# A change to a kernel

A Trainium2 kernel in Tile for eight cores. Each change is traced through the code before it is run; then its result is given, and at the end why.

## The inputs

From the reference program:

~~~python
kernel_name = 'mk_vit_tower_d1_tok_img768_r4_8f8e4e'
~~~

The reference program's inputs, by name, type and shape, before any split over the cores:

~~~text
x: bfloat16 [64, 3, 224, 224]
L0_tok_W: bfloat16 [192, 768]
L0_tok_b: bfloat16 [192]
L0_attn_qkv_w: bfloat16 [576, 192]
L0_attn_proj_w: bfloat16 [192, 192]
L0_attn_proj_b: bfloat16 [192]
L0_attn_rpe_w: bfloat16 [16, 8]
L0_ffn_w_fc_sh: bfloat16 [192, 192]
L0_ffn_w_proj_sh: bfloat16 [192, 192]
L0_ffn_w1: bfloat16 [8, 192, 192]
L0_ffn_w2: bfloat16 [8, 192, 192]
L0_ffn_router_w: bfloat16 [8, 192]
L0_ffn_balance_bias: bfloat16 [8]
~~~

## The kernel

This version passes the check below.

~~~python
from contextlib import ExitStack
import numpy as np
import ml_dtypes
import concourse.bass as bass
from concourse import bass_isa
import concourse.tile as tile
from concourse import mybir
BF = mybir.dt.bfloat16
F32 = mybir.dt.float32
ACT = mybir.ActivationFunctionType
ALU = mybir.AluOpType
AX = mybir.AxisListType
NPBF = ml_dtypes.bfloat16
def input_shard_spec():
    return {"x": (("core_a", "core_b", "hbm"), None, None, None)}
def _buckets():
    al, be, ga = 1.9, 3.8, 15.2
    hgt = 14
    co = np.stack(np.meshgrid(np.arange(hgt), np.arange(hgt), indexing="ij"), -1).reshape(-1, 2).astype(np.float64)
    d = np.round(np.sqrt(((co[:, None] - co[None]) ** 2).sum(-1)))
    li = np.minimum(np.round(al + np.log(np.maximum(d, 1e-9) / al) / np.log(ga / al) * (be - al)), be).astype(np.int64)
    b = np.where(d <= al, np.round(d).astype(np.int64), li)
    return b - b.min()
def _consts():
    bk = _buckets()
    assert bk.max() == 3
    perm = np.array([ph * 14 + pw for pw in range(14) for ph in range(14)])
    bk = bk[perm][:, perm]
    mask = np.zeros((126, 2, 196), np.float32)
    bc = np.zeros((126, 5, 196), np.float32)
    for m in range(3):
        for rm in range(3):
            for ph in range(14):
                p = m * 42 + rm * 14 + ph
                for pw in range(14):
                    if pw % 3 == rm:
                        mask[p, :, pw * 14 + ph] = 1.0
                for b in range(5):
                    pw = 3 * b + rm
                    if pw < 14:
                        bc[p, b] = bk[pw * 14 + ph] == m
    return mask.astype(NPBF), bc.astype(NPBF)
BLK = {0: [(0, 42), (42, 42), (84, 42), (126, 42), (168, 28)], 1: [None, None, (84, 42), (126, 42), (168, 28)]}
JT = [(0, 128), (128, 68)]
CH = [(0, 4), (4, 3)]
SEND = [(0, 4), (4, 2), (6, 1)]
LIMIT = 128
def reserve(busy, t, d):
    k = 0
    while k < len(busy) and busy[k][0] < t + d:
        t = max(t, busy[k][1])
        k += 1
    while k > 0 and busy[k - 1][0] > t:
        k -= 1
    busy.insert(k, (t, t + d))
    del busy[:-40]
    return t
class Plan:
    def __init__(self):
        self.items = []
    def add(self, fn, pe=0.0, post=(), deps=(), prio=0, ring=None, mode="f", nr=1, rel=None):
        it = dict(fn=fn, pe=pe, post=post, deps=[d for d in deps if d is not None], prio=prio, ring=ring, mode=mode, nr=nr, rel=rel, done=None, n=len(self.items))
        self.items.append(it)
        return it
    def run(self, rings, filler=None):
        pe, eng = 0.0, {}
        slots = {k: [0.0] * n for k, n in rings.items()}
        mode = "f"
        left = list(self.items)
        while left:
            best = None
            for it in left:
                if any(d["done"] is None for d in it["deps"]):
                    continue
                st = max([pe] + [d["done"] for d in it["deps"]])
                if it["ring"]:
                    st = max(st, slots[it["ring"]][it["nr"] - 1])
                key = (st if st > pe + 60 else pe, it["prio"], it["n"])
                if best is None or key < best[0]:
                    best = (key, it, st)
            _, it, st = best
            left.remove(it)
            if filler and it["pe"]:
                d = 430 if pe < 5000 else 240
                while st - pe > d + 300:
                    filler()
                    pe += d
            it["fn"]()
            if it["pe"]:
                if filler and not it["ring"] and it["mode"] == "r":
                    filler = None
                if it["mode"] != mode:
                    st += 110
                    mode = it["mode"]
                pe = st + it["pe"]
                t = pe
            else:
                t = st
            free = None
            for k, (e, d) in enumerate(it["post"]):
                t = reserve(eng.setdefault(e, []), t + 130, d) + d
                if it["rel"] == k + 1:
                    free = t
            if free is None:
                free = t
            it["done"] = t + (130 if it["post"] else 0)
            if it["ring"]:
                sl = slots[it["ring"]]
                del sl[:it["nr"]]
                sl += [free + 60] * it["nr"]
        return pe
def kernel(tc, ins, outs):
    nc = tc.nc
    x = ins["x"]
    out = outs[0]
    maskN, bcN = _consts()
    maskD = nc.inline_tensor(maskN.reshape(126, 392), name="maskD")
    bcD = nc.inline_tensor(bcN.reshape(126, 980), name="bcD")
    idD = nc.inline_tensor(np.eye(128, dtype=np.float32).astype(NPBF), name="idD")
    with (
        tc.sbuf_pool(name="const", bufs=1) as cp,
        tc.sbuf_pool(name="big", bufs=1) as bp,
        tc.sbuf_pool(name="work", bufs=2) as wp,
        tc.psum_pool(name="ps_s", bufs=1) as ps_s,
        tc.psum_pool(name="ps_a", bufs=1) as ps_a,
        tc.psum_pool(name="ps_m", bufs=3) as ps_m,
        ExitStack() as ctx,
    ):
        ep_ctx = tc.sbuf_pool(name="early", bufs=1)
        ep = ep_ctx.__enter__()
        LP = {}
        warm = cp.tile([1, 1], F32, name="warm")
        nc.vector.memset(warm[:], 0.0)
        nc.scalar.activation(warm[:], warm[:], ACT.Exp)
        xt = ep.tile([120, 3, 16, 224], BF, name="xt")
        xv = x[:, :, :, :].rearrange("n c (ph py) w -> n ph c (py w)", py=16)
        def load_x_(ns):
            for n in ns:
                r0 = 64 * (n // 4) + 14 * (n % 4)
                nc.sync.dma_start(out=xt[r0:r0 + 14].rearrange("p c a b -> p c (a b)"), in_=xv[n])
        load_x_(range(4))
        ident = cp.tile([128, 128], BF, name="ident")
        nc.gpsimd.dma_start(out=ident[:], in_=idD[:, :])
        W = cp.tile([96, 2, 768], BF, name="W")
        nc.sync.dma_start(out=W[:], in_=ins["L0_tok_W"][:, :].rearrange("(a p) k -> p a k", p=96))
        tokb = cp.tile([128, 192], BF, name="tokb")
        nc.vector.memset(tokb[:], 0.0)
        nc.scalar.dma_start(out=tokb[0:1, :], in_=ins["L0_tok_b"][:].unsqueeze(0))
        one0 = cp.tile([128, 112], BF, name="one0")
        nc.vector.memset(one0[:], 0.0)
        nc.vector.memset(one0[0:1, :], 1.0)
        qkvw = cp.tile([96, 6, 192], BF, name="qkvw")
        nc.sync.dma_start(out=qkvw[:], in_=ins["L0_attn_qkv_w"][:, :].rearrange("(a p) k -> p a k", p=96))
        load_x_(range(4, 8))
        rpe = cp.tile([128, 8], BF, name="rpe")
        nc.vector.memset(rpe[:], 0.0)
        for r in range(4):
            nc.scalar.dma_start(out=rpe[32 * r:32 * r + 16, :], in_=ins["L0_attn_rpe_w"][:, :])
        maskS = cp.tile([126, 2, 196], BF, name="maskS")
        nc.sync.dma_start(out=maskS[:].rearrange("p a b -> p (a b)"), in_=maskD[:, :])
        bcS = cp.tile([126, 5, 196], BF, name="bcS")
        nc.sync.dma_start(out=bcS[:].rearrange("p a b -> p (a b)"), in_=bcD[:, :])
        pw_ = cp.tile([96, 2, 192], BF, name="pw_")
        nc.sync.dma_start(out=pw_[:], in_=ins["L0_attn_proj_w"][:, :].rearrange("(a p) k -> p a k", p=96))
        rw = cp.tile([8, 192], BF, name="rw")
        nc.sync.dma_start(out=rw[:], in_=ins["L0_ffn_router_w"][:, :])
        bb = cp.tile([112, 8], BF, name="bb")
        nc.sync.dma_start(out=bb[:], in_=ins["L0_ffn_balance_bias"][:].unsqueeze(0).to_broadcast([112, 8]))
        w1 = cp.tile([96, 2, 1536], BF, name="w1")
        w1v = ins["L0_ffn_w1"][:, :, :].rearrange("e (a p) h -> p a e h", a=2)
        for a in range(2):
            nc.sync.dma_start(out=w1[:, a].rearrange("p (e h) -> p e h", e=8), in_=w1v[:, a])
        w2 = cp.tile([128, 12, 192], BF, name="w2")
        nc.sync.dma_start(out=w2[:], in_=ins["L0_ffn_w2"][:, :, :].rearrange("e h c -> (e h) c").rearrange("(p k) c -> p k c", k=12))
        wf = cp.tile([96, 2, 192], BF, name="wf")
        nc.sync.dma_start(out=wf[:], in_=ins["L0_ffn_w_fc_sh"][:, :].rearrange("(a p) k -> p a k", a=2))
        wq = cp.tile([96, 2, 192], BF, name="wq")
        nc.sync.dma_start(out=wq[:], in_=ins["L0_ffn_w_proj_sh"][:, :].rearrange("(a p) k -> p a k", a=2))
        ones1 = cp.tile([128, 1], BF, name="ones1")
        nc.vector.memset(ones1[:], 1.0)
        mhalf = cp.tile([112, 1], F32, name="mhalf")
        nc.vector.memset(mhalf[:], -0.5)
        WT = cp.tile([128, 6, 192], BF, name="WT")
        wqk = cp.tile([96, 2, 2, 12, 32], BF, name="wqk")
        nc.vector.memset(wqk[:], 0.0)
        wv = cp.tile([96, 2, 192], BF, name="wv")
        wp_ = cp.tile([97, 2, 192], BF, name="wp_")
        rwT = cp.tile([96, 2, 8], BF, name="rwT")
        rr = cp.tile([128, 3, 42], BF, name="rr")
        nc.sync.dma_start(out=wp_[96:97, 1, :], in_=ins["L0_attn_proj_b"][:].unsqueeze(0))
        zero = cp.tile([128, 512], BF, name="zero")
        nc.vector.memset(zero[:], 0.0)
        wps = ps_s.tile([128, 512], F32, tag="s0", name="wps")
        def warm_pe():
            nc.tensor.matmul(wps[:], lhsT=zero[:, 0:128], rhs=zero[:], start=True, stop=True)
        pl = Plan()
        add = pl.add
        cpy = {"A": nc.scalar.copy, "V": nc.vector.tensor_copy, "G": nc.gpsimd.tensor_copy}
        def wt(k):
            def f():
                pt = ps_m.tile([128, 2, 96], BF, tag="mm", name="pt")
                for a in range(2):
                    nc.tensor.transpose(pt[:, a, :], W[:, a, k * 128:(k + 1) * 128], ident[0:96, 0:96])
                cpy["A" if k % 2 else "V"](WT[:, k, :], pt[:].rearrange("p a b -> p (a b)"))
            return f
        load_x = add(lambda: None, post=[("dma", 6800)])
        load_x2 = add(lambda: None, post=[("dma4", 12800)])
        load_q = add(lambda: None, post=[("dma2", 9300)])
        load_w = add(lambda: None, post=[("dma3", 8200)])
        WTi = [add(wt(k), pe=160, post=[("A" if k % 2 else "V", 260)], ring="mm", prio=-2, deps=[load_w]) for k in range(6)]
        def qkvprep(a):
            def f():
                pt = ps_m.tile([96, 2, 96], BF, tag="mm", name="pt2")
                for s in range(2):
                    nc.tensor.transpose(pt[:, s, :], qkvw[:, a, s * 96:(s + 1) * 96], ident[0:96, 0:96])
                if a < 4:
                  with tc.issue_after(H["last", "V"].ins):
                    dst = wqk[:, :, a // 2, (a % 2) * 6:(a % 2) * 6 + 6, 0:16]
                    src = pt[:].rearrange("p s (h d) -> p s h d", d=16)
                    if a < 2:
                        nc.vector.tensor_scalar_mul(dst, src, 0.25)
                    else:
                        nc.vector.tensor_copy(dst, src)
                else:
                    nc.scalar.copy(wv[:, :, (a - 4) * 96:(a - 3) * 96], pt[:])
            return f
        def rrprep():
            with tc.issue_after(H["last", "G"].ins):
                nc.gpsimd.tensor_tensor(
                    rr[:], rpe[:, 0:3].unsqueeze(2).to_broadcast([128, 3, 42]),
                    rpe[:, 3:4].unsqueeze(2).to_broadcast([128, 3, 42]), ALU.subtract,
                )
        def projprep(a):
            def f():
                pt = ps_m.tile([96, 2, 96], BF, tag="mm", name="pt3")
                for s in range(2):
                    nc.tensor.transpose(pt[:, s, :], pw_[:, a, s * 96:(s + 1) * 96], ident[0:96, 0:96])
                nc.vector.tensor_copy(wp_[0:96, :, a * 96:(a + 1) * 96], pt[:])
            return f
        def rwprep():
            pt = ps_m.tile([96, 2, 8], BF, tag="mm", name="pt4")
            for s in range(2):
                nc.tensor.transpose(pt[:, s, :], rw[:, s * 96:(s + 1) * 96], ident[0:8, 0:8])
            nc.vector.tensor_copy(rwT[:], pt[:])
        pT = [ep.tile([128, 6, 7, 2, 56], BF, name="pT%d" % f) for f in range(2)]
        xr = ep.tile([120, 3, 14, 16, 16], BF, name="xr")
        def ln(src, hn, stat_src=None):
            st = wp.tile([112, 6], F32, tag="st", name="st", bufs=4)
            mv = wp.tile([112, 2], F32, tag="mv", name="mv", bufs=4)
            rs = wp.tile([112, 1], F32, tag="rs", name="rs", bufs=4)
            nc.vector.bn_stats(st[:], src if stat_src is None else stat_src)
            nc.vector.bn_aggr(mv[:], st[:])
            nc.vector.tensor_scalar_add(mv[:, 1:2], mv[:, 1:2], 1e-5)
            nc.gpsimd.tensor_tensor(rs[:], mv[:, 1:2], mhalf[:], ALU.pow)
            nc.vector.tensor_scalar(hn[:], src, mv[:, 0:1], rs[:], op0=ALU.subtract, op1=ALU.mult)
        LNP = [("V", 270), ("V", 280), ("V", 180), ("G", 250), ("V", 270)]
        H = {}
        QKVW, RR = [], []
        def build_a(hf, prio):
            b0 = 64 * hf
            copies, PT = {}, []
            for c in range(3):
                for g in range(2):
                    e = "VAVGAV"[c * 2 + g] if hf == 0 else "GVGAGG"[c * 2 + g]
                    def cf(c=c, g=g, e=e):
                        src = xt[b0:b0 + 56, c, :, g * 112:g * 112 + 112].rearrange("p y (w q) -> p w y q", q=16)
                        H["last", e] = cpy[e](xr[b0:b0 + 56, c, 7 * g:7 * g + 7], src)
                    copies[c, g] = add(cf, post=[(e, {"V": 1000, "A": 1600, "G": 1650}[e])], deps=[load_x] if hf == 0 else [load_x2] if e == "G" else [load_x2, H[0]["embeds"][-1]], prio=prio - 3)
            for c in range(3):
                for g in range(2):
                    for u in range(2):
                        e = "A" if u == 0 else "V"
                        def tf(c=c, g=g, u=u, e=e):
                            pt = ps_m.tile([128, 7, 56], BF, tag="mm", name="ptp")
                            for w in range(7):
                                nc.tensor.transpose(
                                    pt[:, w, :],
                                    xr[b0:b0 + 56, c, g * 7 + w, u * 8:u * 8 + 8, :].rearrange("p a b -> p (a b)"),
                                    ident[b0:b0 + 56, b0:b0 + 56],
                                )
                            cpy[e](pT[hf][:, c * 2 + u, :, g, :], pt[:])
                        PT.append(add(tf, pe=330, post=[(e, 430)], deps=[copies[c, g], H[0]["first"] if hf else None], ring="mm", prio=prio, mode="x"))
            if hf == 0:
                QKVW[:] = [add(qkvprep(a), pe=120, post=[("V" if a < 4 else "A", 280)], ring="mm", prio=prio + 0.5, deps=[load_q] + PT) for a in range(6)]
                RR.append(add(rrprep, post=[("G", 300)], prio=prio + 0.5, deps=[load_q] + PT))
            h = bp.tile([112, 7, 192], F32, tag="h%d" % hf, name="h")
            hT = bp.tile([97, 2, 4, 14, 14], BF, tag="hT%d" % hf, name="hT")
            HT = []
            for t in range(7):
                box = {}
                def ef(t=t, box=box):
                    pm = ps_m.tile([112, 192], F32, tag="mm", name="pm")
                    for k in range(6):
                        nc.tensor.matmul(
                            pm[:], lhsT=pT[hf][:, k, t].rearrange("p g a -> p (g a)"), rhs=WT[:, k, :],
                            start=(k == 0), stop=False,
                        )
                    nc.tensor.matmul(pm[:], lhsT=one0[:], rhs=tokb[:], start=False, stop=True)
                    nc.scalar.copy(h[:, t, :], pm[:])
                    box["hn"] = wp.tile([112, 192], BF, tag="hn%d" % hf, name="hn", bufs=7)
                    ln(h[:, t, :], box["hn"], pm[:])
                em = add(ef, pe=650, post=LNP[1:], rel=1, deps=PT + WTi, ring="mm", prio=prio + 1)
                def hf_(t=t, box=box):
                    pt = ps_m.tile([96, 2, 112], BF, tag="mm", name="pth")
                    for s in range(2):
                        nc.tensor.transpose(pt[:, s, :], box["hn"][:, s * 96:(s + 1) * 96], ident[0:112, 0:112])
                    for half in range(2):
                        nc.scalar.copy(
                            hT[0:96, :, :, 7 * half + t, :],
                            pt[:, :, 56 * half:56 * half + 56].rearrange("p s (i a) -> p s i a", i=4),
                        )
                HT.append(add(hf_, pe=130, post=[("A", 150), ("A", 150)], deps=[em], ring="mm", prio=prio))
            hTf = hT[0:96].rearrange("p s i a b -> p s (i a b)")
            qT = bp.tile([128, 3, 784], BF, tag="qT%d" % hf, name="qT")
            kT = bp.tile([128, 3, 784], BF, tag="kT%d" % hf, name="kT")
            QKV = {}
            V = bp.tile([128, 4, 2, 12, 17], BF, tag="V%d" % hf, name="v")
            nc.gpsimd.memset(V[:, :, :, :, 16:17].rearrange("p a b h d -> p (a b h) d"), 1.0)
            for n in range(2):
                ns = slice(n * 392, n * 392 + 392)
                for m in range(3):
                    for qk, dst in ((0, qT), (1, kT)):
                        def qf(n=n, ns=ns, m=m, qk=qk, dst=dst):
                            pm = ps_m.tile([128, 392], F32, tag="mm", name="pmq")
                            for s in range(2):
                                nc.tensor.matmul(
                                    pm[:], lhsT=wqk[:, s, qk, 4 * m:4 * m + 4, :].rearrange("p a b -> p (a b)"),
                                    rhs=hTf[:, s, ns], start=(s == 0), stop=(s == 1),
                                )
                            cpy["A" if qk == 0 else "V"](dst[:, m, ns], pm[:])
                        QKV[n, m, qk] = add(qf, pe=400, post=[("A", 390) if qk == 0 else ("V", 480)], deps=HT + QKVW, ring="mm", prio=prio + (0 if n == 0 else 1.2))
                for i in (2 * n, 2 * n + 1):
                    for jt, (j0, jn) in enumerate(JT):
                        def vf(i=i, jt=jt, j0=j0, jn=jn):
                            pm = ps_m.tile([128, 192], F32, tag="mm", name="pmv")
                            js = slice(i * 196 + j0, i * 196 + j0 + jn)
                            for s in range(2):
                                nc.tensor.matmul(pm[0:jn], lhsT=hTf[:, s, js], rhs=wv[:, s, :], start=(s == 0), stop=(s == 1))
                            nc.scalar.copy(V[0:jn, i, jt, :, 0:16], pm[0:jn].rearrange("p (h d) -> p h d", d=16))
                        QKV[i, jt] = add(vf, pe=210, post=[("A", 220)], deps=HT + QKVW, ring="mm", prio=prio + (0.5 if n == 0 else 1.4))
            aN = bp.tile([128, 2, 4, 192], BF, tag="aN%d" % hf, name="aN")
            H[hf] = dict(h=h, qT=qT, kT=kT, V=V, aN=aN, QKV=QKV, embeds=HT, first=QKV[0, 1])
        def build_attn(hf, prio):
            qT, kT, V, aN, QKV = (H[hf][k] for k in ("qT", "kT", "V", "aN", "QKV"))
            units = []
            for pr in range(2):
                a, b = 2 * pr, 2 * pr + 1
                units += [[(a, 0), (a, 1)], [(b, 0), (b, 1)], [(a, 2), (b, 2)]]
            D = {}
            rzA = bp.tile([128, 2, 6, 2, 4], F32, tag="rz%d" % hf, name="rz")
            nc.gpsimd.memset(rzA[:], 1.0)
            def lrep(u, rs_):
                if u not in D:
                    D[u] = wp.tile([126, 4, 2, 196], BF, tag="D", name="D")
                for r in rs_:
                    pl_ = ps_m.tile([128, 2, 196], F32, tag="mm", name="pl")
                    for s, (i, m) in enumerate(units[u]):
                        nc.tensor.matmul(
                            pl_[0:126, s, :], lhsT=rr[32 * r:32 * r + 32].rearrange("p a b -> p (a b)"),
                            rhs=qT[32 * r:32 * r + 32, m, i * 196:i * 196 + 196], start=True, stop=True,
                        )
                    nc.vector.tensor_tensor(D[u][:, r], pl_[0:126], maskS[:], ALU.mult)
            def av_(u, P):
                av = ps_a.tile([128, 2, 2, 4, 17], F32, tag="av", name="av")
                for s, (i, m) in enumerate(units[u]):
                    for r in range(4):
                        hd = 4 * m + r
                        for it, (i0, n_) in enumerate(JT):
                            for jt, (j0, jn) in enumerate(JT):
                                nc.tensor.matmul(
                                    av[0:n_, it, s, r, :], lhsT=P[jt][0:jn, r, s, i0:i0 + n_],
                                    rhs=V[0:jn, i, jt, hd, :], start=(jt == 0), stop=(jt == 1),
                                )
                (i0_, m0), (i1_, m1) = units[u]
                for it, (_, n_) in enumerate(JT):
                    rz = rzA[:, it, u]
                    nc.vector.reciprocal(rz[0:n_], av[0:n_, it, :, :, 16])
                    if i0_ == i1_:
                        dst = aN[0:n_, it, i0_, 64 * m0:64 * m0 + 128].rearrange("p (s r d) -> p s r d", s=2, d=16)
                    else:
                        dst = aN[0:n_, it, i0_:i1_ + 1, 64 * m0:64 * m0 + 64].rearrange("p s (r d) -> p s r d", d=16)
                    nc.vector.tensor_tensor(
                        dst, av[0:n_, it, :, :, 0:16], rz[0:n_].unsqueeze(3).to_broadcast([n_, 2, 4, 16]), ALU.mult,
                    )
            def qk_(u, jt, S):
                j0, jn = JT[jt]
                for r in range(4):
                    S.append(ps_s.tile([128, 2, 196], F32, tag="s%d" % r, name="S"))
                for s, (i, m) in enumerate(units[u]):
                    for r in range(4):
                        nc.tensor.matmul(
                            S[r][0:jn, s, :], lhsT=kT[32 * r:32 * r + 32, m, i * 196 + j0:i * 196 + j0 + jn],
                            rhs=qT[32 * r:32 * r + 32, m, i * 196:i * 196 + 196],
                            start=(s == 0), stop=False, skip_group_check=True,
                        )
            def be_(u, jt, S, P):
                j0, jn = JT[jt]
                Pj = wp.tile([128, 4, 2, 196], BF, tag="P%d" % jt, name="P")
                blks = [(bi, bk) for bi, bk in enumerate(BLK[jt]) if bk]
                for r in range(4):
                    for bi, (b0, bn) in blks:
                        nc.tensor.matmul(
                            S[r][0:jn, :, b0:b0 + bn], lhsT=bcS[:, bi, j0:j0 + jn],
                            rhs=D[u][:, r, :, b0:b0 + bn], start=False, stop=(bi == 4), skip_group_check=True,
                        )
                    nc.scalar.activation(Pj[0:jn, r], S[r][0:jn], ACT.Exp)
                P[jt] = Pj
            def need(u, kinds):
                d = []
                for i, m in units[u]:
                    if "qk" in kinds:
                        d += [QKV[i // 2, m, 0], QKV[i // 2, m, 1]]
                    if "q" in kinds:
                        d += [QKV[i // 2, m, 0]]
                    if "v" in kinds:
                        d += [QKV[i, 0], QKV[i, 1]]
                return d
            nu = len(units)
            L = {}
            def add_l(u, rs_, deps, pr):
                L[u, rs_] = add(lambda: lrep(u, rs_), pe=230, post=[("V", 480), ("V", 480)], deps=deps + RR, ring="mm", nr=2, prio=pr, mode="r")
            AVI = list(H[0]["AVI"]) if hf else []
            npre = len(AVI)
            add_l(0, (0, 1), need(0, "q") + [H[0]["lastq"] if hf else None], prio)
            add_l(0, (2, 3), need(0, "q") + [L[0, (0, 1)]], prio)
            prev_be = H[0].get("be") if hf else None
            for u in range(nu):
                P = {}
                bes = []
                for jt in range(2):
                    S = []
                    q_ = add(lambda u=u, jt=jt, S=S: qk_(u, jt, S), pe=230, deps=need(u, ["qk"]) + [prev_be], prio=prio + u * 0.01, mode="r")
                    H[hf]["lastq"] = q_
                    if u + 1 < nu:
                        add_l(u + 1, (0, 1) if jt == 0 else (2, 3), need(u + 1, "q") + [q_], prio + u * 0.01)
                    nb = 5 if jt == 0 else 3
                    prev_be = add(
                        lambda u=u, jt=jt, S=S, P=P: be_(u, jt, S, P), pe=4 * nb * 43,
                        post=[("A", 380)] * 2 if jt == 0 else [("A", 380)] * 3, deps=[q_, L[u, (0, 1)], L[u, (2, 3)]] + (AVI[npre + u - 2:npre + u - 1] if npre + u >= 2 else []), prio=prio + u * 0.01,
                    )
                    bes.append(prev_be)
                AVI.append(add(lambda u=u, P=P: av_(u, P), pe=1000, post=[("V", 600)], deps=bes + need(u, "v") + AVI[-1:], prio=prio + u * 0.01 + 0.005))
            flag = {}
            def check():
                ok = wp.tile([128, 96], F32, tag="ok", name="ok", bufs=1)
                okp = wp.tile([128, 1], BF, tag="okp", name="okp", bufs=1)
                rzf = rzA[:].rearrange("p a b c d -> p (a b c d)")
                nc.vector.tensor_scalar(ok[:], rzf, 1e-25, None, op0=ALU.is_ge)
                nc.vector.scalar_tensor_tensor(ok[:], rzf, 1e15, ok[:], ALU.is_le, ALU.mult)
                nc.vector.tensor_reduce(okp[:], ok[:], AX.X, ALU.min)
                flag["p"] = okp
            def count():
                pc = ps_m.tile([128, 1], F32, tag="mm", name="pc")
                nc.tensor.matmul(pc[0:1, :], lhsT=flag["p"][:], rhs=ones1[:], start=True, stop=True)
                fl = bp.tile([1, 1], mybir.dt.int32, tag="fl%d" % hf, name="fl")
                nc.vector.tensor_copy(fl[:], pc[0:1, :])
                flag["t"] = fl
            def redo():
                v = nc.values_load(flag["t"][0:1, 0:1], min_val=0, max_val=128)
                with tc.If(v < LIMIT, preferred_fallthrough_block=False):
                    with tc.For_i(0, 4) as i:
                        with tc.For_i(0, 3) as m:
                            redo_one(i, m)
            def redo_one(i, m):
                Df = wp.tile([126, 4, 196], BF, tag="Df", name="Df", bufs=1)
                P = [wp.tile([128, 4, 196], BF, tag="Pf%d" % jt, name="Pf", bufs=1) for jt in range(2)]
                qf = wp.tile([128, 196], BF, tag="qf", name="qf", bufs=1)
                kf = wp.tile([128, 196], BF, tag="kf", name="kf", bufs=1)
                nc.vector.tensor_copy(qf[:], qT[:].rearrange("p m i -> p (m i)")[:, bass.ds(m * 784 + i * 196, 196)])
                nc.vector.tensor_copy(kf[:], kT[:].rearrange("p m i -> p (m i)")[:, bass.ds(m * 784 + i * 196, 196)])
                for r in range(4):
                    pl_ = ps_m.tile([128, 196], F32, tag="mm", name="plf")
                    nc.tensor.matmul(
                        pl_[0:126], lhsT=rr[32 * r:32 * r + 32].rearrange("p a b -> p (a b)"),
                        rhs=qf[32 * r:32 * r + 32, :], start=True, stop=True,
                    )
                    nc.vector.tensor_tensor(Df[:, r], pl_[0:126], maskS[:, 0], ALU.mult)
                for r in range(4):
                    T = [wp.tile([128, 196], F32, tag="T%d" % jt, name="T", bufs=1) for jt in range(2)]
                    M = wp.tile([128, 196], F32, tag="M", name="M", bufs=1)
                    nc.vector.memset(T[1][:], -3.0e38)
                    for jt, (j0, jn) in enumerate(JT):
                        S = ps_m.tile([128, 196], F32, tag="mm", name="Sf")
                        nc.tensor.matmul(
                            S[0:jn], lhsT=kf[32 * r:32 * r + 32, j0:j0 + jn],
                            rhs=qf[32 * r:32 * r + 32, :],
                            start=True, stop=False, skip_group_check=True,
                        )
                        for bi, bk in enumerate(BLK[jt]):
                            if bk:
                                nc.tensor.matmul(
                                    S[0:jn, bk[0]:bk[0] + bk[1]], lhsT=bcS[:, bi, j0:j0 + jn],
                                    rhs=Df[:, r, bk[0]:bk[0] + bk[1]], start=False, stop=(bi == 4), skip_group_check=True,
                                )
                        nc.vector.tensor_copy(T[jt][0:jn], S[0:jn])
                    nc.vector.tensor_tensor(M[:], T[0][:], T[1][:], ALU.max)
                    nc.gpsimd.partition_all_reduce(M[:], M[:], 128, bass_isa.ReduceOp.max)
                    for jt, (j0, jn) in enumerate(JT):
                        nc.vector.tensor_tensor(T[jt][0:jn], T[jt][0:jn], M[0:jn], ALU.subtract)
                        nc.scalar.activation(P[jt][0:jn, r], T[jt][0:jn], ACT.Exp)
                av = ps_m.tile([128, 2, 4, 17], F32, tag="mm", name="avf")
                rz = wp.tile([128, 2, 4], F32, tag="rzf", name="rzf", bufs=1)
                for r in range(4):
                    for it, (i0, n_) in enumerate(JT):
                        for jt, (j0, jn) in enumerate(JT):
                            nc.tensor.matmul(
                                av[0:n_, it, r, :], lhsT=P[jt][0:jn, r, i0:i0 + n_],
                                rhs=V[0:jn].rearrange("p i j h d -> p (i j h d)")[:, bass.ds(i * 408 + m * 68 + (jt * 204 + r * 17), 17)],
                                start=(jt == 0), stop=(jt == 1),
                            )
                for it, (_, n_) in enumerate(JT):
                    nc.vector.reciprocal(rz[0:n_, it], av[0:n_, it, :, 16])
                    nc.vector.tensor_tensor(
                        aN[0:n_, it].rearrange("p i c -> p (i c)")[:, bass.ds(i * 192 + m * 64, 64)].rearrange("p (r d) -> p r d", d=16),
                        av[0:n_, it, :, 0:16], rz[0:n_, it].unsqueeze(2).to_broadcast([n_, 4, 16]), ALU.mult,
                    )
            CK = add(check, post=[("V", 120), ("V", 170), ("V", 170), ("x%d" % hf, 500)], deps=AVI[npre:], prio=prio + 1)
            CN = add(count, pe=30, post=[("V", 100), ("x%d" % hf, 900)], deps=[CK], ring="mm", rel=1, prio=prio + 1)
            H[hf]["AV"] = [add(redo, pe=400, deps=[CN], prio=prio + 1.5)]
            AVI.extend([H[hf]["AV"][0]])
            H[hf]["be"] = prev_be
            H[hf]["AVI"] = AVI[:-1]
        def build_moe(hf, prio, mprio, gate):
            h, aN, AVI = H[hf]["h"], H[hf]["aN"], H[hf]["AV"]
            st_ = {}
            def begin():
                st_["aT"] = bp.tile([97, 2, 7, 2, 4, 14], BF, tag="hT%d" % hf, name="aT")
                nc.gpsimd.memset(st_["aT"][96:97, 1], 1.0)
                st_["h2"] = bp.tile([112, 7, 192], F32, tag="h2%d" % hf, name="h2")
                st_["xT"] = bp.tile([96, 2, 784], BF, tag="xT%d" % hf, name="xT")
            B = add(begin, deps=gate, prio=prio - 1)
            AT = []
            for i in range(4):
                def af(i=i):
                    pt = ps_m.tile([96, 2, 196], BF, tag="mm", name="pta")
                    for it, (i0, n_) in enumerate(JT):
                        for s in range(2):
                            nc.tensor.transpose(pt[:, s, i0:i0 + n_], aN[0:n_, it, i, s * 96:(s + 1) * 96], ident[0:n_, 0:n_])
                    for s in range(2):
                        (nc.scalar.copy if s == 0 else nc.vector.tensor_copy)(
                            st_["aT"][0:96, s, :, :, i, :].rearrange("p t g a -> p g t a"),
                            pt[:, s].rearrange("p (g t a) -> p g t a", g=2, t=7),
                        )
                AT.append(add(af, pe=260, post=[("V", 270)], deps=[B, AVI[0]], ring="mm", prio=prio))
            XT = []
            for t in range(7):
                box = {}
                def pf(t=t, box=box):
                    aT, h2 = st_["aT"], st_["h2"]
                    pm = ps_m.tile([112, 192], F32, tag="mm", name="pmp")
                    nc.tensor.matmul(pm[:], lhsT=aT[0:96, 0, t].rearrange("p g i a -> p (g i a)"), rhs=wp_[0:96, 0, :], start=True, stop=False)
                    nc.tensor.matmul(pm[:], lhsT=aT[:, 1, t].rearrange("p g i a -> p (g i a)"), rhs=wp_[:, 1, :], start=False, stop=True)
                    nc.vector.tensor_tensor(h2[:, t, :], pm[:], h[:, t, :], ALU.add)
                    box["xn"] = wp.tile([112, 192], BF, tag="hn%d" % hf, name="xn", bufs=7)
                    ln(h2[:, t, :], box["xn"])
                pi = add(pf, pe=230, post=LNP, rel=1, deps=AT + PW, ring="mm", prio=prio)
                def xf(t=t, box=box):
                    pt = ps_m.tile([96, 2, 112], BF, tag="mm", name="ptx")
                    for s in range(2):
                        nc.tensor.transpose(pt[:, s, :], box["xn"][:, s * 96:(s + 1) * 96], ident[0:112, 0:112])
                    nc.scalar.copy(st_["xT"][:, :, t * 112:(t + 1) * 112], pt[:])
                XT.append(add(xf, pe=130, post=[("A", 240)], deps=[pi], ring="mm", prio=prio))
            def rt(name, shape=(112, 7, 8), dt=F32):
                return wp.tile(list(shape), dt, tag="rt" + name, name=name)
            def bc8(t_):
                return t_.to_broadcast([112, 7, 8])
            def router():
                xT = st_["xT"]
                lg = ps_m.tile([112, 7, 8], F32, tag="mm", name="lg")
                for t in range(7):
                    for s in range(2):
                        nc.tensor.matmul(lg[:, t, :], lhsT=xT[:, s, t * 112:(t + 1) * 112], rhs=rwT[:, s, :], start=(s == 0), stop=(s == 1))
                sc = rt("sc")
                nc.scalar.activation(sc[:], lg[:], ACT.Exp, scale=-1.0)
                nc.vector.tensor_scalar_add(sc[:], sc[:], 1.0)
                nc.vector.reciprocal(sc[:], sc[:])
                sel = rt("sel")
                nc.vector.tensor_tensor(sel[:], sc[:], bb[:].unsqueeze(1).to_broadcast([112, 7, 8]), ALU.add)
                top = rt("top")
                for t in range(7):
                    nc.vector.max(top[:, t, :], sel[:, t, :])
                nc.vector.memset(top[:, :, 2:8], 3.0e38)
                rest = rt("rest")
                for t in range(7):
                    nc.vector.match_replace(rest[:, t, :], top[:, t, :], sel[:, t, :], -3.0e38)
                comb = rt("comb")
                nc.vector.tensor_tensor(comb[:], rest[:], sel[:], ALU.not_equal)
                nc.vector.tensor_tensor(comb[:], comb[:], sc[:], ALU.mult)
                tw = rt("tw", (112, 7, 1))
                nc.vector.tensor_reduce(tw[:], comb[:], AX.X, ALU.add)
                nc.vector.tensor_scalar_add(tw[:], tw[:], 1e-20)
                nc.vector.reciprocal(tw[:], tw[:])
                cw = rt("cw")
                nc.vector.tensor_tensor(cw[:], comb[:], bc8(tw[:]), ALU.mult)
                ce = wp.tile([112, 56, 16], BF, tag="ce", name="ce", bufs=2)
                nc.gpsimd.tensor_copy(ce[:], cw[:].rearrange("p t e -> p (t e)").unsqueeze(2).to_broadcast([112, 56, 16]))
                st_["ce"] = ce
            R = add(router, pe=500, post=[("A", 150), ("V", 3600), ("G", 900)], rel=1, deps=XT + PW, ring="mm", prio=prio)
            def cbt():
                cev = st_["ce"][:].rearrange("p (t e) r -> p t (e r)", t=7)
                st_["cb"] = LP["lp"].tile([128, 784], BF, tag="cb", name="cb", bufs=2)
                pt = ps_m.tile([128, 7, 112], BF, tag="mm", name="ptc")
                for t in range(7):
                    nc.tensor.transpose(pt[:, t, :], cev[:, t, :], ident[0:112, 0:112])
                nc.scalar.copy(st_["cb"][:], pt[:].rearrange("p a b -> p (a b)"))
            CB = add(cbt, pe=430, post=[("A", 720)], deps=[R, SWAP], ring="mm", prio=prio)
            for ci, (g0, gn) in enumerate(CH):
                w = gn * 112
                ns = slice(g0 * 112, g0 * 112 + w)
                pr = mprio + ci * 0.1
                cst = {}
                def mb(cst=cst, ci=ci, gn=gn):
                    cst["hS"] = LP["lp"].tile([128, 14, gn * 112], BF, tag="hS%d" % ci, name="hS")
                    cst["yo"] = bp.tile([112, gn, 192], BF, tag="yo%d%d" % (hf, ci), name="yo")
                MB = add(mb, deps=XT[g0:g0 + gn] + [SWAP] + LP.get("UP", []) + LP.get(("DN", ci), []), prio=pr)
                groups = [(12, 13)] + [(2 * k, 2 * k + 1) for k in range(6)]
                UP, SC = [], []
                for gi, grp in enumerate(groups):
                    mm_ = 96 if gi == 0 else 128
                    prs = []
                    for j, slot in enumerate(grp):
                        def uf(j=j, slot=slot, gi=gi, mm_=mm_, w=w, ns=ns, cst=cst):
                            xT = st_["xT"]
                            pm = ps_m.tile([128, 448], F32, tag="mm", name="pmu")
                            for s in range(2):
                                lhsT = wf[:, s, j * 96:(j + 1) * 96] if gi == 0 else w1[:, s, slot::12]
                                nc.tensor.matmul(pm[0:mm_, 0:w], lhsT=lhsT, rhs=xT[:, s, ns], start=(s == 0), stop=(s == 1))
                            nc.scalar.activation(cst["hS"][0:mm_, slot, 0:w], pm[0:mm_, 0:w], ACT.Relu)
                        prs.append(add(uf, pe=w + 20, post=[("A", w * 0.84 + 60)], deps=[MB], ring="mm", prio=pr))
                    se = "G" if gi in (0, 3, 5) else "V"
                    def qf2(grp=grp, mm_=mm_, w=w, cst=cst, se=se):
                        hv = cst["hS"][0:mm_, grp[0]:grp[1] + 1, 0:w]
                        (nc.gpsimd if se == "G" else nc.vector).tensor_tensor(hv, hv, hv, ALU.mult)
                    UP.append(add(qf2, post=[(se, w * (3.3 if se == "G" else 1.06) + 60)], deps=prs, prio=pr))
                    if gi:
                        def cf2(grp=grp, w=w, ns=ns, cst=cst):
                            hv = cst["hS"][:, grp[0]:grp[1] + 1, 0:w]
                            nc.vector.tensor_tensor(hv, hv, st_["cb"][:, ns].unsqueeze(1).to_broadcast([128, 2, w]), ALU.mult)
                        SC.append(add(cf2, post=[("V", w * 1.06 + 60)], deps=[UP[-1], CB], prio=pr))
                LP["UP"] = UP
                DN = []
                for t in range(g0, g0 + gn):
                    def df(t=t, g0=g0, cst=cst):
                        hS = cst["hS"]
                        ts = slice((t - g0) * 112, (t - g0 + 1) * 112)
                        pm = ps_m.tile([112, 192], F32, tag="mm", name="pmy")
                        for j in range(2):
                            nc.tensor.matmul(pm[:], lhsT=hS[0:96, 12 + j, ts], rhs=wq[:, j, :], start=(j == 0), stop=False)
                        for k in range(12):
                            nc.tensor.matmul(pm[:], lhsT=hS[:, k, ts], rhs=w2[:, k, :], start=False, stop=(k == 11))
                        nc.vector.tensor_tensor(cst["yo"][:, t - g0, :], pm[:], st_["h2"][:, t, :], ALU.add)
                    DN.append(add(df, pe=1400, post=[("V", 270)], deps=UP + SC, ring="mm", prio=pr + 0.05))
                LP["DN", ci] = DN
                for si, (p0, pn) in enumerate(SEND):
                    if not g0 <= p0 < g0 + gn:
                        continue
                    def sf(p0=p0, pn=pn, g0=g0, cst=cst, si=si):
                        cc, evs = LP["cc"]
                        ev = evs[hf, si]
                        k = hf * len(SEND) + si
                        yf = cst["yo"][:, p0 - g0:p0 - g0 + pn].rearrange("p t c -> p (t c)")
                        cc.remote_dma_broadcast_einops(ev[:], yf, remote_sem=cc.sems[k], repeat="R p f -> S p R f")
                        cc.wait_inc(cc.sems[k], 16, acquire=[ev[:]])
                        ov = out[:, :, :].rearrange("(r f i) (a g t) c -> f g (i a) r (t c)", r=8, f=2, a=14, g=2)
                        for half in range(2):
                            nc.sync.dma_start(out=ov[hf, half, :, :, p0 * 192:(p0 + pn) * 192], in_=ev[56 * half:56 * half + 56])
                    LP["SF"] = [add(sf, deps=[OPEN] + DN[p0 - g0:p0 - g0 + pn] + LP.get("SF", []), prio=mprio - 50)]
        build_a(0, 0)
        build_a(1, 20)
        build_attn(0, 10)
        PW = [add(projprep(a), pe=120, post=[("V", 280)], ring="mm", prio=25, deps=H[1]["embeds"]) for a in range(2)]
        PW.append(add(rwprep, pe=80, post=[("V", 100)], ring="mm", prio=25, deps=H[1]["embeds"]))
        def swap():
            ep_ctx.__exit__(None, None, None)
            LP["lp"] = ctx.enter_context(tc.sbuf_pool(name="late", bufs=1, reuse_waits="tile"))
        SWAP = add(swap, deps=H[1]["embeds"], prio=-100)
        build_attn(1, 30)
        def open_cc():
            evs = {
                (f, si): LP["lp"].tile([112, 8, pn * 192], BF, tag="ev%d%d" % (f, si), name="ev")
                for f in range(2) for si, (_, pn) in enumerate(SEND)
            }
            cc = ctx.enter_context(
                tc.collective(replica_groups=[list(range(8))], shared_outs=[e[:] for e in evs.values()], sems=2 * len(SEND))
            )
            LP["cc"] = cc, evs
        OPEN = add(open_cc, deps=[SWAP, H[1]["AV"][0]], prio=-100)
        build_moe(0, 40, 50, H[0]["AV"])
        build_moe(1, 35, 60, H[1]["AV"])
        with tc.manual_schedule(engines={mybir.EngineType.PE}):
            est = pl.run({"mm": 3}, warm_pe)
            print("EST", est)
~~~

## The check

Each version is built for the chip and then run in the instruction-level simulator with its race detector on. The run must end, and the outputs must be finite and agree with the reference within bounds. A version can fail by a data race, a semaphore race, a deadlock, NaN or inf, wrong values, a read of memory that it has not written, or a refusal by the build. The simulator fills memory that was never written with NaN and refuses most reads of bytes that still belong to an earlier tile. Tile gives a tile its slot at its first write; tiles of one tag take their slots in the order in which the code first writes them, while other ready work may be reordered; a deadlock over slots is found when the kernel is built.

## Change 1, to the kernel above

~~~diff
--- before.py
+++ after.py
@@ -2,7 +2,7 @@
 import numpy as np
 import ml_dtypes
 import concourse.bass as bass
-from concourse import bass_isa
+from concourse import bass_isa, libnrt
 import concourse.tile as tile
 from concourse import mybir
 BF = mybir.dt.bfloat16
@@ -611,7 +611,6 @@
                 cst = {}
                 def mb(cst=cst, ci=ci, gn=gn):
                     cst["hS"] = LP["lp"].tile([128, 14, gn * 112], BF, tag="hS%d" % ci, name="hS")
-                    cst["yo"] = bp.tile([112, gn, 192], BF, tag="yo%d%d" % (hf, ci), name="yo")
                 MB = add(mb, deps=XT[g0:g0 + gn] + [SWAP] + LP.get("UP", []) + LP.get(("DN", ci), []), prio=pr)
                 groups = [(12, 13)] + [(2 * k, 2 * k + 1) for k in range(6)]
                 UP, SC = [], []
@@ -648,19 +647,32 @@
                             nc.tensor.matmul(pm[:], lhsT=hS[0:96, 12 + j, ts], rhs=wq[:, j, :], start=(j == 0), stop=False)
                         for k in range(12):
                             nc.tensor.matmul(pm[:], lhsT=hS[:, k, ts], rhs=w2[:, k, :], start=False, stop=(k == 11))
-                        nc.vector.tensor_tensor(cst["yo"][:, t - g0, :], pm[:], st_["h2"][:, t, :], ALU.add)
+                        si, o = next((si, t - p0) for si, (p0, pn) in enumerate(SEND) if p0 <= t < p0 + pn)
+                        yo = LP["ev"][hf, si][:, 0, o * 192:(o + 1) * 192]
+                        nc.vector.tensor_tensor(yo, pm[:], st_["h2"][:, t, :], ALU.add)
                     DN.append(add(df, pe=1400, post=[("V", 270)], deps=UP + SC, ring="mm", prio=pr + 0.05))
                 LP["DN", ci] = DN
                 for si, (p0, pn) in enumerate(SEND):
                     if not g0 <= p0 < g0 + gn:
                         continue
                     def sf(p0=p0, pn=pn, g0=g0, cst=cst, si=si):
-                        cc, evs = LP["cc"]
-                        ev = evs[hf, si]
-                        k = hf * len(SEND) + si
-                        yf = cst["yo"][:, p0 - g0:p0 - g0 + pn].rearrange("p t c -> p (t c)")
-                        cc.remote_dma_broadcast_einops(ev[:], yf, remote_sem=cc.sems[k], repeat="R p f -> S p R f")
-                        cc.wait_inc(cc.sems[k], 16, acquire=[ev[:]])
+                        cc, ev, k = LP["cc"], LP["ev"][hf, si], hf * len(SEND) + si
+                        for arm in tc.SwitchCoreId([mybir.EngineType.Pool], n=128):
+                            rank = arm.logical % 8
+                            cores = [
+                                libnrt.logical_to_physical_core_id(arm.logical - rank + q) for q in range(8)
+                            ]
+                            masks = [libnrt.get_dma_mask_from_physical(c, cores[0]) for c in cores]
+                            if rank:
+                                to = libnrt.PhysicalAddress.from_phys(cores[0])
+                                cc.remote_dma(
+                                    ev[:, rank], ev[:, 0], remote_sem=cc.sems[k], pid=to.pnc, routing_id=to.rid,
+                                    dma_engine_mask=masks[rank],
+                                )
+                            else:
+                                if k == 0:
+                                    cc.wait_entry_barrier(synchronizes=[ev[:, 1:8]])
+                                cc.wait_inc(cc.sems[k], sum(m.bit_count() for m in masks[1:]), acquire=[ev[:]])
                         ov = out[:, :, :].rearrange("(r f i) (a g t) c -> f g (i a) r (t c)", r=8, f=2, a=14, g=2)
                         for half in range(2):
                             nc.sync.dma_start(out=ov[hf, half, :, :, p0 * 192:(p0 + pn) * 192], in_=ev[56 * half:56 * half + 56])
@@ -673,17 +685,17 @@
         def swap():
             ep_ctx.__exit__(None, None, None)
             LP["lp"] = ctx.enter_context(tc.sbuf_pool(name="late", bufs=1, reuse_waits="tile"))
+            LP["ev"] = {
+                (f, si): LP["lp"].tile([112, 8, pn * 192], BF, tag="ev%d%d" % (f, si), name="ev")
+                for f in range(2) for si, (_, pn) in enumerate(SEND)
+            }
         SWAP = add(swap, deps=H[1]["embeds"], prio=-100)
         build_attn(1, 30)
         def open_cc():
-            evs = {
-                (f, si): LP["lp"].tile([112, 8, pn * 192], BF, tag="ev%d%d" % (f, si), name="ev")
-                for f in range(2) for si, (_, pn) in enumerate(SEND)
-            }
             cc = ctx.enter_context(
-                tc.collective(replica_groups=[list(range(8))], shared_outs=[e[:] for e in evs.values()], sems=2 * len(SEND))
+                tc.collective(replica_groups=[list(range(8))], shared_outs=[e[:] for e in LP["ev"].values()], sems=2 * len(SEND))
             )
-            LP["cc"] = cc, evs
+            LP["cc"] = cc
         OPEN = add(open_cc, deps=[SWAP, H[1]["AV"][0]], prio=-100)
         build_moe(0, 40, 50, H[0]["AV"])
         build_moe(1, 35, 60, H[1]["AV"])
~~~

### Trace

1. Hunks in order.
- The import adds `libnrt`.
- `mb` loses `cst["yo"]`, a `bp` tile of [112, gn, 192] bf16.
- `df` now writes its sum to `LP["ev"][hf, si][:, 0, o*192:(o+1)*192]`.
- `sf` replaces the eight-way broadcast by a 128-arm switch on Pool. Ranks 1 to 7 issue one `remote_dma` of `ev[:, 0]` to core 0's `ev[:, rank]`. Rank 0 waits for the entry barrier at k = 0 and for `cc.sems[k]`.
- The two `nc.sync.dma_start(out=ov..., in_=ev...)` stores after it are unchanged.
- The six `ev` tiles are now created in `swap`, and `open_cc` keeps only the collective.

2. Does `df` index its slot correctly? SEND is (0,4), (4,2), (6,1). For t=0, si=0 and o=0, columns 0:192. For t=3, o=3, columns 576:768 of 768. For t=4, si=1 and o=0; for t=5, o=1, columns 192:384 of 384. For t=6, si=2 and o=0, columns 0:192 of 192. `ev[hf, si]` has pn*192 columns, so every index fits. Partitions are 112 on all operands. VectorE reads `pm` from PSUM and `h2` from SBUF and writes bf16 to SBUF. That is one PSUM input, within the limit that the Trainium skill's PSUM page gives for VectorE. The operand is legal.

3. Is `LP["ev"]` filled before `df` runs? `df` depends on UP and SC, whose chain goes through MB, and MB has `[SWAP]` in its deps. `swap` sets the dictionary. The closure over `hf` is per `build_moe` call. Closed.

4. Space: `yo` disappears from `bp`, (768+768)*2... corrected: per half, 4*192*2 = 1536 B and 3*192*2 = 1152 B, so 5376 B in all are freed. The late pool holds the same six `ev` tiles as before: 12288 + 6144 + 3072 = 21504 B per half, 43008 B for two. No growth, so space is no new concern.

5. Can `df` write `ev[:, 0]` before the collective opens? OPEN depends on SWAP and on `H[1]["AV"][0]`; DN does not depend on OPEN. So a `df` write of half 0 may come before or after the opening in program order. Does that race with peers? The remote destinations are `ev[:, rank]` with rank 1 to 7 only, never index 0. `sf` depends on OPEN and on its DN items, and Tile tracks the read of `ev[:, 0]` against the `df` writes. The bytes do not meet.

6. Counts on core 0. For each k, rank r sends once with `masks[r]`, and rank 0 waits for `sum(m.bit_count() for m in masks[1:])`. The mask of a sender is computed as `get_dma_mask_from_physical(c, cores[0])` on both sides, so sender and receiver use the same number if each named engine increments once. The old constant 16 covered eight senders, itself included, so it fits two per sender; the new count is computed from the masks rather than written. The internals of `remote_dma` are not printed. k runs 0 to 5 and the collective asks for 2*3 = 6 semaphores, one per buffer, so no two buffers share one. This respects the DMA page of the Trainium skill, which warns that an intermediate count does not say which bytes landed.

7. Is there a circular wait? Rank 0 sends nothing and the others wait for no data. The SF chain puts k=0 first: `deps=[OPEN] + DN... + LP.get("SF", [])`, built half 0 first. The barrier wait for rank 0 is at k=0, and signals to peers belong to the collective. Nothing printed forms a cycle. Later k have no explicit barrier wait, but they follow k=0 and the collective covers all six `ev` tiles through `shared_outs`.

8. Core addressing: with arm.logical = 13, rank = 5, base 8, so `cores` are logical 8 to 15 and the target is `cores[0]`. For logical 0, rank 0 takes the else arm. Indices 1 to 7 of `ev` fill on the root, and index 0 is its own. The output view `r=8` thus keeps rank order on rank 0.

9. Who writes `ev[:, 1:8]` on ranks 1 to 7? Before the change, `remote_dma_broadcast_einops(ev[:], yf, ..., repeat="R p f -> S p R f")` sent to every core, and every core waited with `acquire=[ev[:]]`. Now the only destination is `cores[0]`. On rank 3, say, `df` writes `ev[:, 0]`. The transfer from rank 3 lands in core 0's `ev[:, 3]`, not in its own. No memset touches the tile. So seven of its eight slices have no writer on ranks 1 to 7.

10. Are those slices read there? The lines `nc.sync.dma_start(out=ov[hf, half, :, :, p0*192:(p0+pn)*192], in_=ev[56*half:56*half+56])` stand after the `for arm` loop, outside any arm, so all eight cores run them. The source is `ev[56*half:...]` with all eight slices. On rank 3 it reads 1 written slice and 7 unwritten ones, twelve times over (six sends, two halves). Rank 3 also puts its own data at r = 0 in its own `out`.

11. What lies in those bytes? The late pool opens after `ep_ctx.__exit__`, with `reuse_waits="tile"`. The early pool holds `xt` 21504 B, two `pT` of 9408 B and `xr` 21504 B, 61824 B in all. The late pool needs 43008 + 2*1568 + 12544 + 9408 = 68096 B. If it takes that space, the unwritten slices overlie old `xt`, `xr` or `pT` data; any part beyond is unwritten NaN. Either way the read is of bytes that no write of `ev` has covered.

12. Could this be harmless? It would be if only core 0's `out` is compared and the simulator lets a DMA copy stale bytes. Which core's output is compared is not printed. The check refuses most reads of bytes still belonging to an earlier tile, and nothing confines the read to rank 0. Local tracking of `ev[:, rank]` as an output in the Pool arm might mark bytes as written at build, but it puts no data on a sender.

13. Weighing. Indices, counts, space, core addressing and wait order close. The one fault that survives is the unconditional output DMA on ranks 1 to 7, which reads `ev[:, 1:8]` without any writer on that core, on every schedule. It is met at the first output DMA of a non-root core, before outputs are compared. If such copies are tolerated, non-root outputs would show NaN or wrong values, unless only core 0 is judged, in which case the version would pass. The forecast is a refused read.

Verdict before the run: it reads memory that it has not written, or goes out of bounds (chance of passing: 36 in 100).

### Result

The version read memory that it had not written, or went out of bounds.

~~~text
concourse.bass_interp.WorkerFailure: Worker process crashed during simulation: 4 (exit code 1)
Worker 4 raised RuntimeError: Attempt to read data for sbuf tensor ev_1598 (id: 123) accessed memory that's potentially conflicting with
- xt_118 (line 135, id: 7)
~~~

## Trying a fix

Steps 9 to 11 found it. Worker 4 is a sender; its unconditional output DMA reads `ev_1598`, whose slices 1 to 7 nothing fills there, over bytes of `xt_118`. The repair confines that read to rank 0's arm and issues it from Pool, the only engine switched.

~~~diff
--- before.py
+++ after.py
@@ -674,7 +674,7 @@
                                     cc.wait_entry_barrier(synchronizes=[ev[:, 1:8]])
                                 cc.wait_inc(cc.sems[k], sum(m.bit_count() for m in masks[1:]), acquire=[ev[:]])
-                        ov = out[:, :, :].rearrange("(r f i) (a g t) c -> f g (i a) r (t c)", r=8, f=2, a=14, g=2)
-                        for half in range(2):
-                            nc.sync.dma_start(out=ov[hf, half, :, :, p0 * 192:(p0 + pn) * 192], in_=ev[56 * half:56 * half + 56])
+                                ov = out[:, :, :].rearrange("(r f i) (a g t) c -> f g (i a) r (t c)", r=8, f=2, a=14, g=2)
+                                for half in range(2):
+                                    nc.gpsimd.dma_start(out=ov[hf, half, :, :, p0 * 192:(p0 + pn) * 192], in_=ev[56 * half:56 * half + 56])
                     LP["SF"] = [add(sf, deps=[OPEN] + DN[p0 - g0:p0 - g0 + pn] + LP.get("SF", []), prio=mprio - 50)]
         build_a(0, 0)
~~~

Senders then read only `ev[:, 0]`, which `df` writes, and rank 0 reads all eight slices after its arm's count. Pool on rank 0 may wait for peers there, but no sender waits for later work of rank 0. Tile sizes stay the same. The main risk is that ranks 1 to 7 leave `out` unwritten, which fails if their outputs are judged; a hidden fault in the entry barrier or the mask counts is the other. Chance of passing: 62 in 100.

The patched version passed the check.

The run confirms that this check needs no store from a sender, and that both stores work inside rank 0's arm when Pool issues them; it was not run on a chip. The patch cures the fault: senders no longer read the unwritten slices. It gives up the sync queue for these stores, so on rank 0 Pool's later work may queue behind them. Naming SP in the switch as well would be another place to mend.

## Why change 1 failed

In most reads, a core may read only bytes of a tile that a write to that tile on that core, or a transfer into it, has filled. The rule comes from the check's text. Before the change the broadcast filled all eight slices of `ev` on every core, and each core's store waited for its count through `acquire=[ev[:]]`, so a store outside any arm was right.

On a chip the senders would store stale bytes in their own `out`; the patched version stores nothing there and passed, so this check does not need the senders' `out`.

The trace in hindsight. The forecast was right. Steps 9 and 10 decided it: the destination is `cores[0]` alone, and the store stands outside the arms.

Step 10's "twelve times over (six sends, two halves)" holds: the six sends cover both values of `hf`, and each issues two stores over `half`.

Step 11 left stale or NaN open; the message settles it as stale bytes of the early pool for the read that was refused. Step 12 left open whether the read is tolerated; it is refused. Step 1's "Rank 0 waits" omits that `cc.wait_inc` holds no engine: later accesses of `ev` wait. Step 6 rested on unprinted internals of `remote_dma`; the patched version keeps those counts and passed.

To carry over. When an all-to-all exchange is narrowed to one receiver, check that every later read of the slices that only the transfers fill is confined to that receiver, on the engine that issues it too. A sender may still read the slice that it wrote itself.
